# A change to a kernel

A Trainium2 kernel in raw Bass. Each change is traced through the code before it is run; then its result is given, and at the end why.

## The inputs

From the reference program:

~~~python
kernel_name = 'mk_prb_d1_jaxref_r4_5f4b47'
~~~

The reference program's inputs, by name, type and shape:

~~~text
L0_attn_x: float32 [4, 512, 512]
L0_attn_W_in: float32 [512, 512]
L0_attn_W_out: float32 [512, 512]
L0_attn_decay: float32 [512]
L0_attn_bias: float32 [512]
L0_ffn_wg_router: float32 [32, 512]
L0_ffn_w_gate: float32 [32, 512, 352]
L0_ffn_w_up: float32 [32, 512, 352]
L0_ffn_w_down: float32 [32, 352, 512]
L0_ffn_ws_gate: float32 [512, 704]
L0_ffn_ws_up: float32 [512, 704]
L0_ffn_ws_down: float32 [704, 512]
~~~

## The kernel

This version passes the check below. Parts that the changes do not touch are left out, as marked.

~~~python
from contextlib import ExitStack
import concourse.bass as bass
from concourse import mybir
F32 = mybir.dt.float32
F32R = mybir.dt.float32r
F16 = mybir.dt.float16
I16 = mybir.dt.int16
I32 = mybir.dt.int32
ALU = mybir.AluOpType
ACT = mybir.ActivationFunctionType
AX = mybir.AxisListType.X
P = 128
B, S, D = 4, 512, 512
# ... lines 14 to 17 left out
E, F, TOPK = 32, 352, 6
# ... lines 19 to 21 left out
FS_EVEN = FC * P
FS_ODD = 2 * F - FS_EVEN
FULL = (FC - 1) * P
WIDE = P // 2
NARROW = FLAST - WIDE
W_UP = DC * FULL
W_WIDE = 2 * W_UP
W_DOWN = W_WIDE + DC * P
# ... lines 30 to 33 left out
GU = DC * F
WW = 2 * GU + FC * D
PIECES = ((0, GU), (GU, 2 * GU), (2 * GU, WW))
# ... lines 37 to 41 left out
NB_BIG, NB_SMALL = 4, 3
HALF = P // 2
SQ = 32
QUARTERS = P // SQ
MAINB = HEAVY * NB_BIG + (E - HEAVY) * NB_SMALL
# ... lines 47 to 50 left out
ROW = D + E
SCORES = E + 2
BITS = 9
SH = 2 * B - 1
CLOSE = SH + E
UNITS = CLOSE + 1
BATCH = (B - 1,) + tuple(range(B - 1))
TURNED = B - 1
def rank_of(u):
    return u - SH
def shared(u):
    return u < SH or u == CLOSE
def x_half(u):
    return u // 2 % 2 if u < SH else rank_of(u) % 2
def tokens(u):
    return S if shared(u) else SLOTS[rank_of(u)]
def blocks(u):
    return TPB if shared(u) else NB_BIG if rank_of(u) < HEAVY else NB_SMALL
def block_rows(u, t):
    return min(P, tokens(u) - t * P)
def blocks_before(u):
    return sum(blocks(i) for i in range(SH, u))
def gather_rows(u, t):
    return -(-block_rows(u, t) // SQ) * SQ
def weights_ready(u):
    return rank_of(u) + 1 + min(rank_of(u) + 1, HEAVY)
def ends_half(u):
    return not shared(u) and blocks(u) == NB_BIG
def column(u, t):
    return blocks_before(u) + t
def shared_tile(t):
    return TPB * BATCH[t // TPB] + t % TPB
def weight_set(u):
    return u % 2 if u < SH else 2 + rank_of(u)
# ... lines 85 to 102 left out
def gate_done(q):
    return q + 1 - min(B - 1, (q + 1) // 6) - (q > 3 * CLOSE + 1)
# ... lines 105 to 108 left out
def down_loads(n):
    return 2 * raw_loads(n) + (n >= 1 and raw_half(n) == 0) + (n == weight_set(CLOSE))
def xring_loads(t, first):
    return first + t // 4
def build(nc, x, w_in, w_out, decay, bias, wg, w_gate, w_up, w_down, ws_gate, ws_up, ws_down, out,
          xn_rows, table):
    with ExitStack() as ctx:
# ... lines 116 to 161 left out
        xn_all = sb("xnT", [P, 2 * DC * S + 2 * NB_BIG * ROW])
        xnT = xn_all[:, 0:B * DC * S].rearrange("p (b c s) -> p b c s", b=B, c=DC)
# ... lines 164 to 202 left out
        rank_eid = sb("rank_eid", [P, E], I32)
        cnt_i = sb("cnt_i", [P, 4], I32)
        ids = sb("ids", [P, COLS], I32)
        wts = sb("wts", [P, MAINB])
# ... lines 207 to 209 left out
        xe = xn_all[:, 2 * DC * S:2 * DC * S + 2 * NB_BIG * ROW].rearrange("p (t r) -> p t r", r=ROW)
# ... lines 211 to 219 left out
        rows_at = bass.IndirectOffsetOnAxis
# ... lines 221 to 272 left out
        s_wu = sem("unit_weights_ready")
        s_wup = sem("end_weights_ready")
        s_pos = sem("positions_ready")
        s_order = sem("expert_order_ready")
# ... lines 277 to 293 left out
        s_gat = [[sem(f"gathered{i}_{t}") for t in range(4)] for i in range(2)]
# ... lines 295 to 326 left out
        XB_ALL = blocks_before(CLOSE)
        XT_ALL = TURNED + blocks_before(UNITS)
        SPLIT_ALL = splits_before(weight_set(CLOSE)) + len(pieces(CLOSE))
        def shared_down(s):
            lo = (2 * DC * FS_EVEN, 2 * GU)[s]
            return raw_all[:, lo:lo + FC * D]
# ... lines 333 to 375 left out
        def act_y(u, t):
            return (NB_BIG - 1) * rank_of(u) + t + 1
        def quarters(queue, u, which=range(QUARTERS)):
            par, last = x_half(u), blocks(u) - 1
            for t in range(blocks(u)):
                queue.wait_ge(s_gat[par][t], 16 * (rank_of(u) // 2 + 1))
            for a_ in which:
                for b in range(QUARTERS):
                    n = blocks(u) if b * SQ < block_rows(u, last) else last
                    queue.dma_start(xq[par][a_ * SQ:(a_ + 1) * SQ, 0:n, b, :],
                                    xe[b * SQ:(b + 1) * SQ, 4 * par:4 * par + n, a_ * P:(a_ + 1) * P]
                                    ).then_inc(s_xq[par], 16)
        @block.sync
        def _(sp):
            def load_tile(slot, src):
                sp.dma_start(xring[:, slot, :], src).then_inc(s_x[slot], 16)
            def tile_rows(dram, t):
                return dram[bass.ds(P * t, P), :]
            def load_set(h, before, g_src, u_src, d_src):
                for j, src in ((0, g_src), (1, u_src)):
                    if before is not None:
                        sp.wait_ge(s_w, gate_up_split(before))
                    lo, hi = PIECES[j]
                    sp.dma_start(raw[:, h, lo:hi].rearrange("p (c f) -> p c f", c=DC), src
# ... lines 400 to 402 left out
                lo, hi = PIECES[2]
                full = (FC - 1) * P
                sp.dma_start(raw[:, h, lo:hi - D].rearrange("p (c d) -> p c d", d=D),
                             d_src(0, full).rearrange("(c p) d -> p c d", p=P)).then_inc(s_ld[2][h], 16)
                sp.dma_start(raw[0:FLAST, h, hi - D:hi], d_src(full, F)).then_inc(s_ld[2][h], 16)
            def shared_set(s, before=None):
# ... lines 409 to 421 left out
                for at_ in range(0, P, f - FULL):
                    sp.dma_start(down[at_:at_ + f - FULL, FC - 1, :], ws_down[a + FULL:a + f, :]
# ... lines 424 to 429 left out
            def rank_set(r, before):
                e = sp.value_load(rank_eid[0:1, r:r + 1], min_val=0, max_val=E - 1)
# ... lines 432 to 483 left out
            sp.wait_ge(s_order, 1)
# ... lines 485 to 508 left out
            quarters(sp, CLOSE - 1)
            shared_set(1, CLOSE - 2)
# ... lines 511 to 513 left out
            sp.wait_ge(s_xt, TURNED + blocks_before(CLOSE - 1))
# ... lines 515 to 519 left out
            for t in range(TPB):
                sp.dma_start(xe[:, t, 0:D], tile_rows(x, last0 + t)).then_inc(s_xc, 16)
            more = sp.value_load(cnt_i[0:1, 0:1], min_val=0, max_val=XMAX)
# ... lines 523 to 528 left out
            with sp.If(more > 0):
                with sp.Fori(0, more) as k:
                    sp.wait_ge(s_w, SPLITS * k + SPLIT_ALL)
                    e = sp.value_load(eid[0:1, bass.ds(k, 1)], min_val=0, max_val=E - 1)
# ... lines 533 to 535 left out
        def _(pool):
# ... lines 537 to 544 left out
            pool.wait_ge(s_pool0, 2)
            def io(ap, pattern, base, mult):
                g.iota(ap, pattern=pattern, base=base, channel_multiplier=mult,
                       allow_small_or_imprecise_dtypes=True).then_inc(s_const, 1)
            io(iota_e[:], [[1, E]], 0, 0)
            io(blk128[:], [[P, XMAX]], 0, 0)
            io(here128[:], [[0, 1]], 0, P)
            io(first128[:, 0:HEAVY], [[NB_BIG * P, HEAVY]], 0, 0)
            io(first128[:, HEAVY:E], [[NB_SMALL * P, E - HEAVY]], HEAVY * NB_BIG * P, 0)
            io(no_token[:, 0:S], [[1, S]], T, 0)
            io(no_token[:, S:SEG], [[1, P]], T, 0)
            g.memset(one[:], 1.0).then_inc(s_const, 1)
            g.memset(ones[:], 1.0).then_inc(s_const, 1)
            g.memset(earlier[:], 1.0).then_inc(s_const, 1)
            g.memset(same_e[:], 0.0).then_inc(s_const, 1)
            g.memset(of_rank[:], 1.0).then_inc(s_const, 1)
            g.memset(scores[:, :, E:SCORES], -1.0).then_inc(s_const, 1)
            consts = 13
            def mark(ap, compare, fill, base, mult, step):
                nonlocal consts
                pool.wait_ge(s_const, consts)
                g.affine_select(out=ap, in_=ap, compare_op=compare, fill=fill, base=base,
                                pattern=[[step, ap.shape[1]]], channel_multiplier=mult
                                ).then_inc(s_const, 1)
                consts += 1
            mark(earlier[:], ALU.is_gt, 0.0, 0, -1, E)
            for b in range(B):
                mark(same_e[:], ALU.not_equal, 1.0, -E * b, 1, -1)
            for lo, nb, q0 in ((0, NB_BIG, 0), (HEAVY, NB_SMALL, HEAVY * NB_BIG)):
                ranks_of = of_rank[:, lo:lo + HEAVY]
                mark(ranks_of, ALU.is_gt, 0.0, 1 - q0, 1, -nb)
                mark(ranks_of, ALU.is_gt, 0.0, q0 + nb, -1, nb)
            pool.wait_ge(s_const, consts)
            g.tensor_tensor(by_e[:], same_e[:], iota_e[:], ALU.mult).then_inc(s_const, 1)
            pool.wait_ge(s_nat[1], 16)
            for dst in (xn_rows, out):
                w = dst.shape[1]
                pool.dma_start(dst[T:ROWS, :].rearrange("(a p) d -> p a d", p=P),
                               zrow[:, 0:w].unsqueeze(1).to_broadcast([P, 4, w])).then_inc(s_zero, 16)
            pool.dma_start(table.rearrange("(p s) one -> p (s one)", p=P), zrow).then_inc(s_zero, 16)
            pool.wait_ge(s_wd, 1)
            for j in range(TPB):
                pool.dma_start(xn_rows[0:T, D:ROW].rearrange("(b j p) e -> j p b e", b=B, j=TPB)[j],
                               wd[:].rearrange("p (j b e) -> p j b e", j=TPB, b=B)[:, j]
                               ).then_inc(s_wst, 16)
            pool.wait_ge(s_seg, 1)
            pool.wait_ge(s_zero, 48)
            for b in range(B):
                if b > 0:
                    pool.wait_ge(s_segst, 16 * b)
                at_ = slice(E * b, E * (b + 1))
                pool.indirect_dma_start(
                    out=table[:, :], in_=seg[at_, :], in_offset=None,
                    out_offset=rows_at(ap=seg_at[0:E, b:b + 1], axis=0)).then_inc(s_segst, 16)
            pool.wait_ge(s_segst, 16 * B)
            pool.dma_start(table.rearrange("(e s) one -> e (s one)", e=E)[:, CAP:CAP + P], seg[0:E, S:SEG]
                           ).then_inc(s_segst, 16)
            pool.wait_ge(s_segst, 16 * (B + 1))
            pool.wait_ge(s_row, 2)
            for i, n in ((0, MAINB), (1, XMAX)):
                pool.indirect_dma_start(
                    out=tabrow[0:n, i, :], out_offset=None, in_=table[:, :],
                    in_offset=rows_at(ap=row_at[0:n, i:i + 1], axis=0)).then_inc(s_tabl, 16)
            def gather(u):
                for t in range(blocks(u)):
                    n, col = gather_rows(u, t), column(u, t)
                    pool.indirect_dma_start(
                        out=xe[0:n, 4 * x_half(u) + t, :], out_offset=None, in_=xn_rows[:, :],
                        in_offset=bass.IndirectOffsetOnAxis(ap=ids[0:n, col:col + 1], axis=0),
                        bounds_check=ROWS - 1).then_inc(s_gat[x_half(u)][t], 16)
            def scatter(u):
                if u > SH:
                    pool.wait_ge(s_scat, 16 * blocks_before(u))
                for t in range(blocks(u)):
                    n, col = block_rows(u, t), column(u, t)
                    if t < NB_BIG - 1:
                        pool.wait_ge(s_ya, act_y(u, t))
                    else:
                        pool.wait_ge(s_yv, rank_of(u) + 1)
                    pool.indirect_dma_start(
# ... lines 625 to 639 stand in the diff
            for i in range(4):
                pool.wait_ge(s_xns[i], 16 * TILES // 4)
            pool.wait_ge(s_xt, TURNED)
# ... lines 643 to 649 stand in the diff
                    gather(u + 2)
                if u == SH + 1:
                    for i in range(4):
                        pool.wait_ge(s_sst[i], 16 * TPB)
                if u > SH:
                    scatter(u - 1)
            scatter(CLOSE - 1)
            def wait(semaphore, value):
                pool.wait_ge(semaphore, value)
                pool.sem_inc(s_turn, 1)
            more = pool.value_load(cnt_i[0:1, 0:1], min_val=0, max_val=XMAX)
            with pool.If(more > 0):
                pool.wait_ge(s_scat, 16 * XB_ALL)
                pool.wait_ge(s_fst, 16 * TPB)
                with pool.Fori(0, more) as k:
                    col = k + MAINB
                    g.tensor_copy(gidx[:], ids[:, bass.ds(col, 1)]).then_inc(s_gi, 1)
                    g.tensor_copy(sidx[:], ids[:, bass.ds(col, 1)]).then_inc(s_gi, 1)
                    wait(s_gi, 3 * k + 2)
                    wait(s_xt, k + XT_ALL)
                    pool.indirect_dma_start(
                        out=xe[:, 0, :], out_offset=None, in_=xn_rows[:, :],
                        in_offset=bass.IndirectOffsetOnAxis(ap=gidx[:], axis=0),
                        bounds_check=ROWS - 1).then_inc(s_xg, 16)
                    wait(s_xg, 16 * k + 16)
                    e = pool.value_load(eid[0:1, bass.ds(k, 1)], min_val=0, max_val=E - 1)
                    g.tensor_copy(swt[:], xe[:, 0, bass.ds(e + D, 1)]).then_inc(s_gi, 1)
                    g.tensor_copy(xe[:, 1, 0:D].rearrange("p (a i s) -> p a s i", a=QUARTERS, s=DC),
                                  xe[:, 0, 0:D].rearrange("p (a s i) -> p a s i", a=QUARTERS, s=DC)
                                  ).then_inc(s_xgn, 1)
                    wait(s_ya, k + (NB_BIG - 1) * E + 1)
                    pool.indirect_dma_start(
                        out=out[:, :], in_=y_sb[0], in_offset=None,
                        out_offset=bass.IndirectOffsetOnAxis(ap=sidx[:], axis=0),
                        bounds_check=ROWS - 1, compute_op=ALU.add).then_inc(s_scat, 16)
                    wait(s_scat, 16 * k + 16 * (XB_ALL + 1))
        @block.scalar
        def _(act):
            a = nc.scalar
            act.dma_start(wgT[:].rearrange("p c e -> p (c e)"), wg).then_inc(s_wgl, 16)
            act.dma_start(dec[:, 0, :], decay.rearrange("(p m) -> p m", m=DC)).then_inc(s_decl, 16)
            def copy(dst, src, scale=1.0):
                return a.activation(dst, src, ACT.Copy, scale=scale)
            def w_hi_piece(u, j):
                n = weight_set(u)
                half = raw_half(n)
                if j == DOWN:
                    act.wait_ge(s_ld[2][half], 16 * down_loads(n))
                else:
                    act.wait_ge(s_ld[min(j, UP)][half], 16 * raw_loads(n))
                if u >= SH:
                    act.wait_ge(s_dd if j == DOWN else s_ud,
                                3 * u if u == SH and j == NARROW_GU else 3 * (u - 1))
                copy(to_split(w_hi, u, j), from_raw(u, j)).then_inc(s_wh, 1)
            def deviation(t):
                act.wait_ge(s_var, t // 2 + 1)
                a.activation(std[:, t:t + 2], mv[:, t:t + 2, 1], ACT.Sqrt, bias=epst[:]
                             ).then_inc(s_std, 1)
            def normalise(t):
                act.wait_ge(s_norm, t // 2 + 1)
                if t >= 4:
                    act.wait_ge(s_byq, t - 3)
                    act.wait_ge(s_xnt, t - 3)
                a.activation(rows[:, t % 4, :], x_tile(t),
                             ACT.Identity, scale=rstd[:, t:t + 1], bias=nmr[:, t:t + 1]
                             ).then_inc(s_xn, 1)
            def reorder(t):
                act.wait_ge(s_xn, t + 1)
                if t >= 4:
                    act.wait_ge(s_xns[t % 4], 16 * (t // 4))
                copy(by_quarter[:, t % 4, :].rearrange("p (a s i) -> p a s i", a=QUARTERS, s=DC),
                     rows[:, t % 4, :].rearrange("p (a i s) -> p a s i", a=QUARTERS, s=DC)
                     ).then_inc(s_byq, 1)
            def xg_hi(i):
                if i == 1:
                    act.wait_ge(s_st, DC * B)
                else:
                    act.wait_ge(s_ud, 6 * (i - 1))
                copy(xT_hi[i % 2][:], xnT[:, BATCH[i]]).then_inc(s_xth, 1)
            def silu(q):
                u = q // 3
                if wide_only(u) and q % 3 == FC - 1:
                    act.wait_ge(s_ud, q + 1)
# ... lines 733 to 743 left out
            def silu_narrow(u):
                act.wait_ge(s_f, rank_of(u) + 1)
                n = tokens(u)
                a.activation(sg[P - NARROW:P, 0:n], h_sb[WIDE:FLAST, 0:n], ACT.Silu).then_inc(s_sgf, 1)
            def h_hi(q):
                act.wait_ge(s_h, q + 1)
                if q % 3 == 2 and not shared(q // 3):
                    act.wait_ge(s_he, rank_of(q // 3) + 1)
                n, k = tokens(q // 3), kf(q)
                if ends_half(q // 3):
                    full = (NB_BIG - 1) * P
# ... lines 755 to 885 left out
            def xt_hi(u, t):
# ... lines 887 to 889 left out
                copy(xT_hi[x_half(u)][:, :, t * P:t * P + n],
                     xT_raw[x_half(u)][:, :, t * P:t * P + n]).then_inc(s_xth, 1)
            def y_out(u, t):
                n, col = block_rows(u, t), column(u, t)
                act.wait_ge(s_yd, y_done(u, t))
                act.wait_ge(s_wu, weights_ready(u))
# ... lines 896 to 899 left out
                copy(y_sb[t][0:n, :], p_y[t][0:n, :], scale=wts[0:n, col:col + 1]).then_inc(s_ya, 1)
            def y_low(u):
                t = NB_BIG - 1
                n, col = block_rows(u, t), column(u, t)
                act.wait_ge(s_yd, y_done(u, t))
                act.wait_ge(s_wup, rank_of(u) + 1)
# ... lines 906 to 909 left out
                copy(y_sb[t][0:n, :], p_y[t][HALF:HALF + n, :], scale=wts[HALF:HALF + n, col:col + 1]
                     ).then_inc(s_ylo, 1)
            for u in range(UNITS):
                nxt = u + 1 if SH <= u + 1 < UNITS else None
                split = 1 if u == 0 else nxt
                early = nxt if u >= SH else None
                if u == SH - 1:
# ... lines 917 to 925 left out
                    for t in range(blocks(SH)):
# ... lines 927 to 932 left out
                if u == CLOSE:
                    for t in range(NB_SMALL):
# ... lines 935 to 953 left out
                if early is not None:
                    xt_hi(early, 0)
# ... lines 956 to 960 left out
                if early is not None:
                    xt_hi(early, 1)
                if u > SH:
                    if ends_half(u - 1):
# ... lines 965 to 971 left out
                if early is not None:
                    xt_hi(early, 2)
# ... lines 974 to 978 left out
                if early is not None and blocks(early) > 3:
                    xt_hi(early, 3)
# ... lines 981 to 985 left out
            more = act.value_load(cnt_i[0:1, 0:1], min_val=0, max_val=XMAX)
            with act.If(more > 0):
                with act.Fori(0, more) as k:
                    for j in (0, 1):
                        act.wait_ge(s_ld[j][0], 16 * (k + raw_loads(weight_set(CLOSE)) + 1))
                    act.wait_ge(s_ld[2][0], 32 * k + 16 * (down_loads(weight_set(CLOSE)) + 2))
# ... lines 992 to 1019 left out
        def _(pe):
# ... lines 1021 to 1115 left out
            def gate_up_pass(s, j, c, kc):
                lo = j * W_UP + kc * FULL + c * P
                return [w[:, s, lo:lo + P] for w in (w_hi, w_lo)]
            def wide_pass(s, kc):
                lo = W_WIDE + kc * P
                return [w[:, s, lo:lo + P] for w in (w_hi, w_lo)]
# ... lines 1122 to 1152 left out
            def gate_up(u, c, halves=(GATE, UP)):
# ... lines 1154 to 1159 left out
                for j in halves:
# ... lines 1161 to 1165 left out
                    elif j == 0 and c == 1 and u > SH:
                        pe.wait_ge(s_f, rank_of(u))
                    elif j == 0 and c == 1 and u > 0 and full_last(u - 1):
                        pe.wait_ge(s_h, q - 1)
                    elif j == 1 and c == 0 and u > SH:
                        pe.wait_ge(s_he, rank_of(u))
# ... lines 1172 to 1179 left out
            def x_of(u):
                return xT_hi[x_half(u)], xT_lo[x_half(u)]
            def down(u, c, tiles=None):
# ... lines 1183 to 1186 left out
                if ends_half(u):
# ... lines 1188 to 1191 left out
                lo = W_DOWN + c * D
                for t in tiles or range(blocks(u)):
                    if first:
                        y_free(u, t)
                    if ends_half(u) and t == NB_BIG - 1:
                        t_.matmul(p_y[t][:], hT_end[0:k, q % 2, :], w_hi[0:k, u % 2, lo:lo + D],
                                  start=first, stop=False)
                        mm = t_.matmul(p_y[t][:], hT_end[0:k, q % 2, :], w_lo[0:k, u % 2, lo:lo + D],
                                       start=False, stop=last)
                    elif wide_only(u) and last:
                        t_.matmul(p_y[t][:], hT_hi[:, q % 2, t * P:(t + 1) * P],
                                  w_hi[:, u % 2, lo:lo + D], start=False, stop=False)
                        mm = t_.matmul(p_y[t][:], hT_hi[:, q % 2, t * P:(t + 1) * P],
                                       w_lo[:, u % 2, lo:lo + D], start=False, stop=True)
                    else:
                        mm = three(p_y[t][:],
                                   [v[0:k, q % 2, t * P:(t + 1) * P] for v in (hT_hi, hT_lo)],
                                   [w[0:k, u % 2, lo:lo + D] for w in (w_hi, w_lo)], first, last)
                    if last:
                        mm.then_inc(s_yd, 1)
                if tiles and tiles[-1] < blocks(u) - 1:
# ... lines 1213 to 1217 left out
            def y_free(u, t):
# ... lines 1219 to 1225 left out
                elif t < NB_BIG - 1:
                    pe.wait_ge(s_ya, act_y(u - 1, t))
                else:
                    pe.wait_ge(s_yv, min(rank_of(u), HEAVY))
# ... lines 1230 to 1234 left out
            for u in range(CLOSE):
# ... lines 1236 to 1246 left out
            gate_up(CLOSE, 0, (GATE,))
            down(CLOSE - 1, 2)
            gate_up(CLOSE, 0, (UP,))
            gate_up(CLOSE, 1)
            down(CLOSE, 0)
            gate_up(CLOSE, 2)
            down(CLOSE, 1, range(TPB - 1))
            down(CLOSE, 2, range(TPB - 1))
            down(CLOSE, 1, (TPB - 1,))
            down(CLOSE, 2, (TPB - 1,))
            pe.wait_ge(s_route, 1)
            more = pe.value_load(cnt_i[0:1, 0:1], min_val=0, max_val=XMAX)
            with pe.If(more > 0):
                with pe.Fori(0, more) as k:
                    pe.wait_ge(s_xgn, k + 1)
                    pe.wait_ge(s_xt, k + XT_ALL)
                    for c in range(DC):
                        last = t_.transpose(p_tx[:, c * P:(c + 1) * P], xe[:, 1, c:D:DC], ident[:])
# ... lines 1265 to 1267 left out
                    for c in range(FC):
# ... lines 1269 to 1286 left out
                        if c == 0:
                            pe.wait_ge(s_ya, k + (NB_BIG - 1) * E)
                            pe.wait_ge(s_fin, TPB)
                        lo = W_DOWN + c * D
                        mm = three(p_y[0][:], [v[0:kk, c % 2, 0:P] for v in (hT_hi, hT_lo)],
                                   [w[0:kk, 0, lo:lo + D] for w in (w_hi, w_lo)],
# ... lines 1293 to 1298 left out
        def _(dve):
# ... lines 1300 to 1305 left out
            def low(dst, src, hi):
                return v.tensor_tensor(dst, src, hi, ALU.subtract)
# ... lines 1308 to 1345 left out
            def over_e(ap):
                return ap.unsqueeze(2).to_broadcast([P, TILES, E])
            def down_rows(ap):
                return ap.unsqueeze(1).to_broadcast([P, E, E])
            def along_rows(ap):
                return ap.unsqueeze(2).to_broadcast([P, E, E])
# ... lines 1352 to 1426 left out
            def expert_order():
                for lo in (0, E // 2):
                    rs = slice(lo, lo + E // 2)
                    by_rank = rc.rearrange("p (r e) -> p r e", e=E)
                    link(v.tensor_tensor(by_rank, rank.unsqueeze(1).to_broadcast([P, E // 2, E]),
                                         iota_e[:, rs].unsqueeze(2).to_broadcast([P, E // 2, E]),
                                         ALU.is_equal))
                    link(v.tensor_tensor(by_rank, by_rank,
                                         iota_e[:].unsqueeze(1).to_broadcast([P, E // 2, E]), ALU.mult))
                    link(v.tensor_reduce(tmp[:, rs], by_rank, AX, ALU.add))
                v.tensor_copy(rank_eid[:], tmp).then_inc(s_order, 1)
# ... lines 1438 to 1469 left out
            def extra_experts(k0):
                w = TE // E
                link(v.tensor_tensor(ie(rc), xend.unsqueeze(1).to_broadcast([P, w, E]),
                                     blk128[:, k0:k0 + w].unsqueeze(2).to_broadcast([P, w, E]),
# ... lines 1474 to 1493 left out
            def narrow_sum(u):
                n, p = tokens(u), p_gu[(2 * (3 * u + FC - 1) + 1) % 3]
                dve.wait_ge(s_nl, rank_of(u) + 1)
                v.tensor_tensor(h_sb[WIDE:P, 0:n], p[0:WIDE, 0:n], h_sb[WIDE:P, 0:n], ALU.add
                                ).then_inc(s_f, 1)
            def narrow_h(u):
                n = tokens(u)
                dve.wait_ge(s_sgf, rank_of(u) + 1)
                v.tensor_tensor(h_sb[WIDE:FLAST, 0:n], sg[P - NARROW:P, 0:n], h_sb[P - NARROW:P, 0:n],
                                ALU.mult).then_inc(s_h, 1)
            def h_lo(q):
                dve.wait_ge(s_hth, q + 1)
                n, k = tokens(q // 3), kf(q)
                if ends_half(q // 3):
                    full = (NB_BIG - 1) * P
# ... lines 1509 to 1511 left out
                    low(hT_end[0:k, q % 2, HALF:HALF + n - full], h_sb[0:k, full:n],
# ... lines 1513 to 1595 left out
            st_lo(1)
            scan_of(2, 0)
            scan_of(2, 1)
            dense_weights()
            scan_of(2, 2)
            w_lo_piece(0, GATE)
            w_lo_piece(0, UP)
            scan_of(2, 3)
            places()
            constants()
            st_lo(2)
            scan_of(3, 0)
            shift(0)
            scan_of(3, 1)
            load_order()
            scan_of(3, 2)
            main_slots()
            scan_of(3, 3)
            extra_slots()
            shift(1)
            shift(2)
            st_lo(3)
            w_lo_piece(0, WIDE_GU)
            w_lo_piece(0, NARROW_GU)
            mult(0)
            h_lo(0)
            w_lo_piece(0, DOWN)
            expert_order()
            dve.wait_ge(s_biasl, 16)
            def squares(u, t):
                n = gather_rows(u, t)
                if t == 0:
                    dve.wait_ge(s_ud, 3 * (u - 1))
                    if u == CLOSE:
                        dve.wait_ge(s_xqc, 16 * QUARTERS)
                    else:
                        dve.wait_ge(s_xq[x_half(u)], 16 * QUARTERS * QUARTERS * (rank_of(u) // 2 + 1))
                v.transpose(
                    xT_raw[x_half(u)][:, :, t * P:t * P + n].rearrange("p s (b j) -> p b s j", j=SQ),
                    xq[x_half(u)][:, t, 0:n // SQ, :].rearrange("p b (s i) -> p b s i", s=DC)
                ).then_inc(s_sq, 1)
            def xt_lo(u, t):
                i = blocks_before(u) + t
                n = block_rows(u, t)
                at_ = slice(t * P, t * P + n)
                dve.wait_ge(s_xth, TURNED + i + 1)
                low(xT_lo[x_half(u)][:, :, at_], xT_raw[x_half(u)][:, :, at_],
                    xT_hi[x_half(u)][:, :, at_]).then_inc(s_xt, 1)
            def y_half(u):
                t = NB_BIG - 1
                n, col = block_rows(u, t), column(u, t)
                dve.wait_ge(s_ylo, rank_of(u) + 1)
                v.scalar_tensor_tensor(out=y_sb[t][0:n, :], in0=p_y[t][0:n, :],
                                       scalar=wts[0:n, col:col + 1], in1=y_sb[t][0:n, :],
                                       op0=ALU.mult, op1=ALU.add).then_inc(s_yv, 1)
            def shared_bias(t):
                dve.wait_ge(s_xres[t % 4], 16 * (t // 4 + 1))
                link(v.tensor_tensor(y_sb[t % 4], y_sb[t % 4], bias_b[:], ALU.add))
                dve.wait_ge(s_x[t % 4], 16 * (TILES // 4 + t // 4))
                v.tensor_tensor(xring[:, t % 4, :], xring[:, t % 4, :], y_sb[t % 4], ALU.add
                                ).then_inc(s_xbias, 1)
            def shared_out(t):
                if t < TILES - TPB:
                    dve.wait_ge(s_xbias, t + 1)
                else:
                    dve.wait_ge(s_x[t % 4], 16 * (TILES // 4 + t // 4))
                dve.wait_ge(s_yd, t + 1)
                v.tensor_tensor(xring[:, t % 4, :], p_y[t % 4][:], xring[:, t % 4, :], ALU.add
                                ).then_inc(s_ysh, 1)
            def closing_bias(t):
                dve.wait_ge(s_xc, 16 * TPB)
                link(v.tensor_tensor(xe[:, t, 0:D], xe[:, t, 0:D], bias_b[:], ALU.add))
            def closing_x(t):
                dve.wait_ge(s_x[t], 16 * (TILES // 4 + B))
                link(v.tensor_tensor(xring[:, t, :], xring[:, t, :], xe[:, t, 0:D], ALU.add))
            def closing_out(t):
                dve.wait_ge(s_yd, y_done(CLOSE, t))
                v.tensor_tensor(xring[:, t, :], p_y[t][:], xring[:, t, :], ALU.add).then_inc(s_fin, 1)
            def table_out():
                dve.wait_ge(s_tabt, 1)
# ... lines 1676 to 1686 stand in the diff
                2: (lambda: shift(7), lambda: shift(8), segments),
                3: (main_rows, extra_rows, lambda: extra_experts(0), lambda: extra_experts(TILES)),
                4: (lambda: extra_experts(2 * TILES), lambda: extra_experts(3 * TILES), extra_blocks),
            }
            for u in range(UNITS):
                nxt = u + 1 if SH <= u + 1 < UNITS else None
                split = 1 if u == 0 else nxt
                early = nxt if u >= SH else None
                if u == SH - 1:
                    w_lo_piece(SH, GATE)
                    w_lo_piece(SH, UP)
                    mult(3 * u)
                    h_lo(3 * u)
                    w_lo_piece(SH, WIDE_GU)
                    for t in range(TPB * (u // 2 - 1), TPB * (u // 2)):
                        shared_out(t)
                    mult(3 * u + 1)
                    h_lo(3 * u + 1)
                    w_lo_piece(SH, DOWN)
                    for t in range(blocks(SH)):
                        squares(SH, t)
                        if t > 0:
                            xt_lo(SH, t - 1)
                    xt_lo(SH, blocks(SH) - 1)
# ... lines 1711 to 1716 stand in the diff
                    h_lo(3 * u)
                    for t in range(TPB):
                        closing_bias(t)
                    mult(3 * u + 1)
                    h_lo(3 * u + 1)
                    closing_x(0)
                    closing_x(1)
                    wide_h(u)
                    h_lo(3 * u + 2)
                    closing_x(2)
                    closing_x(3)
                    for t in range(TPB):
                        closing_out(t)
                    continue
                if u > 0:
                    mult(3 * u)
                if u == SH - 2:
                    table_out()
                if u < SH and u % 2 == 1:
                    for t in range(TPB * (u // 2), TPB * (u // 2 + 1)):
                        shared_bias(t)
                if early is not None:
                    squares(early, 0)
                if u > 0:
                    h_lo(3 * u)
                if split is not None:
# ... lines 1743 to 1748 stand in the diff
                if early is not None:
                    xt_lo(early, 1)
                if u > SH and ends_half(u - 1):
                    y_half(u - 1)
                if 2 <= u <= SH and (u % 2 == 0 or u == SH):
                    for t in range(TPB * ((u + 1) // 2 - 1), TPB * ((u + 1) // 2)):
                        shared_out(t)
                if u < SH - 1 and u % 2 == 0:
                    xg_lo(u // 2 + 1)
                if early is not None:
                    squares(early, 2)
                mult(3 * u + 1)
                if early is not None:
                    xt_lo(early, 2)
                h_lo(3 * u + 1)
                if early is not None and blocks(early) > 3:
                    squares(early, 3)
                if split is not None:
                    w_lo_piece(split, WIDE_GU)
                    if not wide_only(split):
                        w_lo_piece(split, NARROW_GU)
                if early is not None and blocks(early) > 3:
                    xt_lo(early, 3)
                for step in routing.get(u, ()):
                    step()
                if full_last(u):
                    mult(3 * u + 2)
                else:
                    wide_h(u)
                if split is not None:
                    w_lo_piece(split, DOWN)
                if u >= SH:
# ... lines 1781 to 1788 stand in the diff
                    for j in range(SPLITS):
                        dve.wait_ge(s_wh, SPLITS * k + SPLIT_ALL + j + 1)
                        low(split_part(w_lo, 0, j), raw_part(0, j), split_part(w_hi, 0, j)
                            ).then_inc(s_w, 1)
                    dve.wait_ge(s_xth, k + XT_ALL + 1)
                    low(xT_lo[0][:, :, 0:P], p_tx[:].rearrange("p (c t) -> p c t", c=DC),
                        xT_hi[0][:, :, 0:P]).then_inc(s_xt, 1)
                    for c in range(FC):
                        qk = 3 * k + 3 * UNITS + c
                        kk = kf(3 * SH + c)
                        dve.wait_ge(s_sg, qk + 1)
                        dve.wait_ge(s_ud, qk + 1)
                        dve.wait_ge(s_ht, qk)
                        p_g, p_u = p_gu[2 * c % 3], p_gu[(2 * c + 1) % 3]
                        if c < FC - 1:
                            v.tensor_tensor(h_sb[:, 0:P], sg[:, 0:P], p_u[:, 0:P], ALU.mult
                                            ).then_inc(s_h, 1)
                        else:
                            v.tensor_tensor(h_sb[0:WIDE, 0:P], sg[0:WIDE, 0:P], p_g[WIDE:P, 0:P],
                                            ALU.mult).then_inc(s_he, 1)
                            dve.wait_ge(s_nl, k + E + 1)
                            v.tensor_tensor(h_sb[WIDE:P, 0:P], p_u[0:WIDE, 0:P], h_sb[WIDE:P, 0:P],
                                            ALU.add).then_inc(s_f, 1)
                            dve.wait_ge(s_sgf, k + E + 1)
                            v.tensor_tensor(h_sb[WIDE:FLAST, 0:P], sg[P - NARROW:P, 0:P],
                                            h_sb[P - NARROW:P, 0:P], ALU.mult).then_inc(s_h, 1)
                        dve.wait_ge(s_hth, qk + 1)
                        low(hT_lo[0:kk, c % 2, 0:P], h_sb[0:kk, 0:P], hT_hi[0:kk, c % 2, 0:P]
                            ).then_inc(s_ht, 1)
_INS = ("x", "W_in", "W_out", "decay", "bias")
_NAMES = ["L0_attn_" + n for n in _INS] + ["L0_ffn_" + n for n in
                                           ("wg_router", "w_gate", "w_up", "w_down", "ws_gate",
                                            "ws_up", "ws_down")]
def kernel(**inputs):
    import numpy as np
    import concourse.bacc as bacc
    from concourse.bass_utils import run_bass_kernel_spmd
    nc = bacc.Bacc("TRN2", target_bir_lowering=False, num_devices=1)
    arrays, args = {}, []
    for name in _NAMES:
        a = np.ascontiguousarray(inputs[name])
        if name == "L0_attn_x":
            a = a.reshape(T, D)
        elif name.endswith("W_in"):
            a = np.ascontiguousarray(a.reshape(P, DC, P, DC).transpose(2, 3, 1, 0)).reshape(P, DC * D)
        elif name.endswith("W_out"):
            a = np.ascontiguousarray(a.T).reshape(P, DC * D)
        elif name.endswith("wg_router"):
            a = np.ascontiguousarray(a.T).reshape(P, DC * E)
        arrays[name] = a
        args.append(nc.dram_tensor(name, a.shape, mybir.dt.from_np(a.dtype), kind="ExternalInput").ap())
    out = nc.dram_tensor("out", (ROWS, D), F32, kind="ExternalOutput").ap()
    xn_rows = nc.dram_tensor("xn_rows", (ROWS, ROW), F32, kind="Internal").ap()
    table = nc.dram_tensor("slot_table", (E * PITCH, 1), F32, kind="Internal").ap()
    build(nc, *args, out, xn_rows, table)
    r = run_bass_kernel_spmd(nc, [arrays], core_ids=[0])
    return r.results[0]["out"][0:T].reshape(B, S, D)
~~~

## The check

Each version is built for the chip and then run in the instruction-level simulator with its race detector on. The run must end, and the outputs must be finite and agree with the reference within bounds. A version can fail by a data race, a semaphore race, a deadlock, NaN or inf, wrong values, a read of memory that it has not written, or a refusal by the build. The simulator fills memory that was never written with NaN and refuses most reads of bytes that still belong to an earlier tile.

## Change 1, to the kernel above

~~~diff
--- before.py
+++ after.py
@@ -625,15 +625,6 @@
                         out=out[:, :], in_=y_sb[t][0:n, :], in_offset=None,
                         out_offset=bass.IndirectOffsetOnAxis(ap=ids[0:n, col:col + 1], axis=0),
                         bounds_check=ROWS - 1, compute_op=ALU.add).then_inc(s_scat, 16)
-            def weights(u):
-                e = pool.value_load(rank_eid[0:1, rank_of(u):rank_of(u) + 1], min_val=0, max_val=E - 1)
-                for t in range(blocks(u)):
-                    pool.wait_ge(s_gat[x_half(u)][t], 16 * (rank_of(u) // 2 + 1))
-                for lo, hi in ((0, NB_SMALL), (NB_SMALL, blocks(u))):
-                    if lo < hi:
-                        n, col, at_ = gather_rows(u, hi - 1), column(u, lo), 4 * x_half(u)
-                        g.tensor_copy(wts[0:n, col:col + hi - lo].unsqueeze(2),
-                                      xe[0:n, at_ + lo:at_ + hi, bass.ds(e + D, 1)]).then_inc(s_wu, 1)
             pool.wait_ge(s_tab, 2)
             pool.wait_ge(s_wst, 16 * TPB)
             pool.wait_ge(s_order, 1)
@@ -643,7 +634,6 @@
             gather(SH)
             gather(SH + 1)
             for u in range(SH, CLOSE):
-                weights(u)
                 if u + 2 < CLOSE:
                     pool.wait_ge(s_xt, TURNED + blocks_before(u + 1))
                     pool.wait_ge(s_wu, weights_ready(u))
@@ -1676,11 +1666,19 @@
                 for lo, hi in ((0, MAINB), (MAINB, COLS)):
                     v.tensor_copy(ids[:, lo:hi], p_tx[:, lo:hi]).then_inc(s_tab, 1)
                 v.memset(hT_end[:].bitcast(F32), 0.0).then_inc(s_pad, 1)
-            def end_weights(u):
-                col = column(u, NB_BIG - 1)
-                dve.wait_ge(s_wu, weights_ready(u))
-                n = gather_rows(u, NB_BIG - 1)
-                v.tensor_copy(wts[HALF:HALF + n, col:col + 1], wts[0:n, col:col + 1]).then_inc(s_wup, 1)
+            def weights(u):
+                e = dve.value_load(rank_eid[0:1, rank_of(u):rank_of(u) + 1], min_val=0, max_val=E - 1)
+                for t in range(blocks(u)):
+                    dve.wait_ge(s_gat[x_half(u)][t], 16 * (rank_of(u) // 2 + 1))
+                for lo, hi in ((0, NB_SMALL), (NB_SMALL, blocks(u))):
+                    if lo < hi:
+                        n, col, at_ = gather_rows(u, hi - 1), column(u, lo), 4 * x_half(u)
+                        v.tensor_copy(wts[0:n, col:col + hi - lo].unsqueeze(2),
+                                      xe[0:n, at_ + lo:at_ + hi, bass.ds(e + D, 1)]).then_inc(s_wu, 1)
+                if ends_half(u):
+                    v.tensor_copy(wts[HALF:HALF + n, col:col + 1].unsqueeze(2),
+                                  xe[0:n, at_ + NB_SMALL:at_ + NB_BIG, bass.ds(e + D, 1)]
+                                  ).then_inc(s_wup, 1)
             routing = {
                 0: (lambda: shift(3), lambda: shift(4)),
                 1: (lambda: shift(5), lambda: shift(6)),
@@ -1711,6 +1709,8 @@
                     mult(3 * u + 2)
                     w_lo_piece(SH, NARROW_GU)
                     h_lo(3 * u + 2)
+                    dve.wait_ge(s_order, 1)
+                    weights(SH)
                     continue
                 if u == CLOSE:
                     mult(3 * u)
@@ -1743,6 +1743,8 @@
                     w_lo_piece(split, GATE)
                 if early is not None:
                     xt_lo(early, 0)
+                    if early < CLOSE:
+                        weights(early)
                     squares(early, 1)
                 if split is not None:
                     w_lo_piece(split, UP)
@@ -1781,8 +1783,6 @@
                     narrow_sum(u)
                     narrow_h(u)
                 h_lo(3 * u + 2)
-                if ends_half(u):
-                    end_weights(u)
             more = dve.value_load(cnt_i[0:1, 0:1], min_val=0, max_val=XMAX)
             with dve.If(more > 0):
                 with dve.Fori(0, more) as k:
~~~

### Trace

1. The diff, hunk by hunk.
- Hunk 1 removes the Pool `weights(u)`: a `value_load` of `rank_eid`, waits on `s_gat`, copies from `xe` to `wts`, increments of `s_wu`.
- Hunk 2 removes its call from the Pool loop.
- Hunk 3 removes `end_weights` and adds a DVE `weights(u)` with the same copies, plus a third copy into `wts[HALF:HALF + n]` on `s_wup`.
- Hunk 4 adds `dve.wait_ge(s_order, 1)` and `weights(SH)` at the end of unit `SH - 1`.
- Hunk 5 adds `weights(early)` after `xt_lo(early, 0)` for `early < CLOSE`.
- Hunk 6 removes the call `end_weights(u)`.

2. Numbers. `SH` = 7, `CLOSE` = 39, `TURNED` = 3. `HEAVY` is left out; `of_rank[:, lo:lo + HEAVY]` serving both groups implies 16. Then `MAINB` = 64 + 48 = 112. Ranks 0 to 15 have four blocks, ranks 16 to 31 have three.

3. Do the counts survive? `weights(7)` comes from hunk 4, and `weights(8)` to `weights(38)` from hunk 5, in rank order. A four-block unit adds 2 to `s_wu`, a three-block unit 1. `weights_ready` gives 2 at rank 0, 32 at rank 15, 33 at rank 16, 48 at rank 31, equal to the running totals. `s_wup` gains 1 per heavy rank, and `y_low` waits for `rank_of(u) + 1`: 1 to 16. Each semaphore has DVE as its single incrementer.

4. Is `rank_eid` written before the new load? `v.tensor_copy(rank_eid[:], tmp).then_inc(s_order, 1)` is on DVE, in `expert_order()`. The Trainium skill, "VectorE: DVE Perf Modes", warns that a same-engine read after write needs a semaphore. `dve.wait_ge(s_order, 1)` precedes the first `value_load`, and all later loads follow it in the stream. Closed by hunk 4.

5. Are the `xe` reads ordered after the gathers? `weights(u)` waits `s_gat[x_half(u)][t] >= 16 * (rank // 2 + 1)`: 16 for ranks 0 and 1, 128 for ranks 14 and 15, 256 for rank 31. For `t = 3` only heavy ranks gather and only they wait, 8 per half, up to 128. Rows `0:gather_rows` and columns `D:ROW` are covered, since the gather writes `xe[0:n, 4 * x_half(u) + t, :]`.

6. Is the third copy finished before `gather(u + 2)` overwrites `xe`? This read is new: `end_weights` read `wts`, not `xe`. It reads `xe[0:n, at_ + 3, e + D]` and increments `s_wup`. The Pool waits `s_wu >= weights_ready(u)`, which names only the first two copies, and never waits on `s_wup` in the printed lines. Its other wait is `s_xt >= TURNED + blocks_before(u + 1)`, which needs the last `xt_lo` of unit `u`.

7. Middle trips. For `u` = 8, `weights(8)` is issued in iteration 7 after `xt_lo(8, 0)`. `xt_lo(8, 1)`, `(8, 2)` and `(8, 3)` come later in the DVE stream. The Pool wait before `gather(10)` is 3 + 8 = 11, reached by `xt_lo(8, 3)`. The Trainium skill, "PSUM — Partial Sum Buffer", states that the VectorE queue is strict FIFO and that an engine-attached increment fires at completion. So a later DVE instruction's increment stands behind the third copy's read. Ranks 1 to 15 all have this form, and light ranks have no third copy.

8. First trip. For `u` = 7 the order is reversed: `xt_lo(SH, blocks(SH) - 1)` comes earlier in iteration 6, and `weights(SH)` is last. Before `gather(9)` the Pool waits `s_xt >= 3 + 4 = 7`, met by `xt_lo(7, 3)`, which precedes the copies. It then waits `s_wu >= 2`, met by the second copy. The third copy is issued after both increments.

9. Does `gather(9)` touch the same bytes? Rank 2 has `x_half` 0 and four blocks, so for `t = 3` it writes `xe[0:n, 3, :]`, all 544 columns from partition 0. The third copy of `weights(7)` reads `xe[0:n, 3:4, e + 512]`. Both `n` are at least 32, so the ranges overlap whatever `e` is.

10. Is there another wait before that gather? By the hunk headers, old lines 643 to 649 are `gather(SH)`, `gather(SH + 1)`, the `for`, `weights(u)`, the `if` and the two waits, and line 650 is `gather(u + 2)`. Nothing is hidden between them. `gather` itself contains no wait. The earlier Pool waits, `s_tab`, `s_wst`, `s_order`, `s_xns` and `s_xt >= 3` among them, all name events before `weights(7)`. The `s_sst` wait and `scatter`, which leads indirectly to `s_wup` through `s_yv` and `s_ylo`, come after `gather(9)` in the Pool stream. The DVE read and the DMA write of `xe[:, 3]` are therefore unordered. In practice the short copy would end before the DMA lands, so values could be right, but no semaphore says so.

11. Removed waits on the Pool. The Pool loses its `s_gat` waits. `gather(u + 2)` is still behind `gather(u)`, because DVE waited on `s_gat` before incrementing `s_wu`. The increments on `s_gat[par][t]` stay ordered with DVE's wait the same way. The wait in `quarters` is covered by `s_xt`, through `s_xq` and `squares`. For units 37 and 38 no later gather of the loop follows. The closing `sp.dma_start(xe[:, t, 0:D], ...)` touches columns below `D` only. The overflow gather into `xe[:, 0, :]` follows `s_scat >= 16 * XB_ALL`, which depends on `y_out` and its `s_wu` wait.

12. Deadlock? `weights(early)` waits for `gather(early)`. `squares(early, 0)` already waited on `s_xq`, which needs those gathers, so the waits are met at once. `gather(u + 2)` needs `weights(u)`, issued in iteration `u - 1`, before DVE asks for unit `u + 2`. No cycle forms.

13. Operands and neighbours. In the third copy `n` and `col` keep the values of the last loop trip: `gather_rows(u, 3)` and `column(u, 3)`, the same as in `end_weights`. The output starts at partition 64 and the input at 0, with one SBUF input, the form the old copy had with the same `n`. All operands are fp32 SBUF at element alignment. The second and third copies write partitions `0:n` and `64:64 + n` of one column; `y_low` reading `p_y[t][HALF:HALF + n]` implies `n <= 64`, so they are disjoint. `y_half(u)` reads `wts[0:n]` after `s_ylo`, which follows `s_wup`, an increment later than the second copy. The 32 DVE `value_load` calls use registers; the builder's limit is not printed, and the Trainium skill does not say.

14. Weighing. Counts, liveness and ranks 1 to 31 close on printed lines. One fault remains: the third copy of `weights(SH)` against `gather(SH + 2)` on `xe[:, 3]`. The missing order is structural and present on every schedule, at the first routed unit. A build refusal over registers is not supported by anything printed. The forecast is that the race detector stops the run with a data race on `xe`.

Verdict before the run: it fails with a data race (chance of passing: 10 in 100).

### Result

The version failed with a data race.

~~~text
RaceCondition: Single-core race (core 0)
WRITE(xnT) without proper synchronization with prior op READ(xnT) which is DVE instruction #384, but this WRITE is only synchronized with DVE instructions through #383. The current op is SDMA packets on SWDGE queue 0 (qPoolDynamic) engines 0,1,2,3,4,5,6,7,8,9,10,11,12,13,14,15 (#25 on engine 0).
Prior Instruction I-11484 : DVE TensorCopy out=[dt.float32@wts_set+7171:[[112, 64], [1, 1]]] in=[dt.float32@xnT_set:R[DVE_tmp_11482][[8448, 64], [1, 1]]]  update:S[end_weights_ready]++1
Current Instruction I-1872 :  PL DMACopy out=[dt.float32@xnT_set+5728:[[8448, 64], [1, 544]]] in=[dt.float32@xn_rows_set:[[544, 2560], [1, 544]], dt.int32@ids_set+11:[[176, 64], [1, 1]], R[Pool_val_2559_1870]] queue=qPoolDynamic mode=Copy oob_is_err=True cce_op=AluOpType.bypass single_packet=False ant_dge_precooked=False  update:S[gathered0_3]+=16
~~~

## Trying a fix

Steps 8 to 10 found it. Prior #384 is the third copy of `weights(SH)`: `wts` offset 7171 is 64 * 112 + 3. Current `gathered0_3` writes `xnT` at 5728, `xe[:, 3]`, using `ids` column 11. The Pool must also wait on `s_wup`, which this copy alone increments.

~~~diff
--- before.py
+++ after.py
@@ -638,4 +638,6 @@
                     pool.wait_ge(s_xt, TURNED + blocks_before(u + 1))
                     pool.wait_ge(s_wu, weights_ready(u))
+                    if ends_half(u):
+                        pool.wait_ge(s_wup, rank_of(u) + 1)
                     gather(u + 2)
                 if u == SH + 1:
~~~

The count `rank_of(u) + 1` is reached only when the third copy of unit `u` has completed, so its read of `xe` precedes the gather. Only ranks 0 to 15 wait, for counts 1 to 16, all incremented by DVE in order. The copy has no wait beyond those of the first two, so no cycle is added. A later fault hidden by this early stop is the remaining risk; the counts and other overlaps give no sign of one. Chance of passing: 90 in 100.

The patched version passed the check.

The run confirms that the wait on `s_wup` clears the race; the patched version was not run on a chip. It cures the fault. For ranks 1 to 15 the later `xt_lo` increments already gave this order, so the wait adds nothing there. "The Pool must also wait on `s_wup`" is too strong: issuing that copy before the second would let `s_wu` cover it.

## Why change 1 failed

A DMA write needs an order, by a wait, a chain of waits or an explicit drain, after every earlier read of its bytes by a compute instruction. The message states that this write was ordered only after DVE instructions through #383, while the third copy of `weights(SH)` is #384. Before the change, both copies from `xe` counted on `s_wu`, and `end_weights` read `wts`.

The Trainium skill, "Trainium Architecture — The Big Picture", calls unsynchronized access to the same memory a real hazard. On a chip a late copy could take its weights from the rows gathered for rank 2; whether the timing ever allows that was not tested.

The trace in hindsight. Steps 8 to 10 decided it and hold.

Step 2 inferred `HEAVY` = 16, whose definition is left out, from the printed slice `of_rank[:, lo:lo + HEAVY]`; the `wts` row of 112 agrees. Step 13 inferred `n <= 64`; the message shows 64 for this copy. The register doubt of steps 13 and 14 is settled, since the version was built and ran.

Step 10's remark that the short copy would end before the DMA lands was a guess, not run. Step 7's cover for ranks 1 to 15 is not isolated by any run, because the patched version adds the wait for every heavy rank. Step 3's single-incrementer claim covers printed lines only.

To carry over. When a change adds a read of a reused buffer that signals a different semaphore, check that the DMA refilling the buffer is ordered, directly or through a chain of waits, after that semaphore's increment or after the increment of a later compute instruction of the same in-order engine. Check a peeled first trip separately, since its instruction order can differ from the loop's.
